# A change to a kernel

A Trainium2 kernel in raw Bass. Each change is traced through the code before it is run; then its result is given, and at the end why.

## The inputs

From the reference program:

~~~python
kernel_name = 'mk_xattn_seq_d2_seqx_r4_78b9ad'
~~~

The reference program's inputs, by name, type and shape:

~~~text
x: float32 [16, 128, 512]
ctx_2048: float32 [16, 128, 512]
L0_xattn_ln1_w: float32 [512]
L0_xattn_ln1_b: float32 [512]
L0_xattn_ln2_w: float32 [512]
L0_xattn_ln2_b: float32 [512]
L0_xattn_maa_x: float32 [512]
L0_xattn_maa_w1: float32 [512, 160]
L0_xattn_maa_w2: float32 [5, 32, 512]
L0_xattn_maa_stack: float32 [5, 512]
L0_xattn_time_decay: float32 [512]
L0_xattn_decay_w1: float32 [512, 64]
L0_xattn_decay_w2: float32 [64, 512]
L0_xattn_faaaa: float32 [32, 16]
L0_xattn_Wr: float32 [512, 512]
L0_xattn_Wk: float32 [512, 512]
L0_xattn_Wv: float32 [512, 512]
L0_xattn_Wg: float32 [512, 512]
L0_xattn_Wo: float32 [512, 512]
L0_xattn_gn_w: float32 [512]
L0_xattn_gn_b: float32 [512]
L0_xattn_ffn_maa_k: float32 [512]
L0_xattn_ffn_maa_r: float32 [512]
L0_xattn_ffn_Wk: float32 [512, 512]
L0_xattn_ffn_Wr: float32 [512, 512]
L0_xattn_ffn_Wv: float32 [512, 512]
L1_xattn_ln1_scale: float32 [512]
L1_xattn_ln1_offset: float32 [512]
L1_xattn_wq1: float32 [512, 2048]
L1_xattn_bq1: float32 [2048]
L1_xattn_wk1: float32 [512, 2048]
L1_xattn_bk1: float32 [2048]
L1_xattn_wv1: float32 [512, 2048]
L1_xattn_bv1: float32 [2048]
L1_xattn_wo1: float32 [2048, 512]
L1_xattn_bo1: float32 [512]
L1_xattn_bias_k1: float32 [1, 1, 16, 128]
L1_xattn_bias_v1: float32 [1, 1, 16, 128]
L1_xattn_ln2_scale: float32 [512]
L1_xattn_ln2_offset: float32 [512]
L1_xattn_wq2: float32 [512, 2048]
L1_xattn_bq2: float32 [2048]
L1_xattn_wk2: float32 [512, 2048]
L1_xattn_bk2: float32 [2048]
L1_xattn_wv2: float32 [512, 2048]
L1_xattn_bv2: float32 [2048]
L1_xattn_wo2: float32 [2048, 512]
L1_xattn_bo2: float32 [512]
L1_xattn_bias_k2: float32 [1, 1, 16, 128]
L1_xattn_bias_v2: float32 [1, 1, 16, 128]
L1_xattn_ln_mlp_scale: float32 [512]
L1_xattn_ln_mlp_offset: float32 [512]
L1_xattn_w_fc1: float32 [512, 2048]
L1_xattn_b_fc1: float32 [2048]
L1_xattn_w_fc2: float32 [2048, 512]
L1_xattn_b_fc2: float32 [512]
~~~

## The kernel

This version passes the check below. Parts that the changes do not touch are left out, as marked.

~~~python
import math
from contextlib import ExitStack
import numpy as np
import concourse.bass as bass
from concourse import mybir
ALU = mybir.AluOpType
ACT = mybir.ActivationFunctionType
AX = mybir.AxisListType.X
F32 = mybir.dt.float32
FR = mybir.dt.float32r
P = 128
B, L, E = 16, 128, 512
EC = E // P
NQ = B // 4
QT = 4 * L
HS = 16
EPS = 1e-5
NH, KD = 16, 128
F = 2048
SCALE = float(KD) ** -0.5
LORA = 32
# ... lines 22 to 24 left out
VEC = {n: i * EC for i, n in enumerate(VEC_NAMES)}
NV = len(VEC_NAMES) * EC
class Steps:
    def __init__(self, engine, sem, base=0):
        self.engine, self.sem, self.base, self.n = engine, sem, base, 0
    def link(self, instruction):
        self.n += 1
        instruction.then_inc(self.sem, 1)
        self.engine.wait_ge(self.sem, self.base + self.n)
# ... lines 34 to 43 left out
        ins = v.bn_aggr(mv[:, b, :], stats[:, b, :])
    ins.then_inc(stats_ready, 1)
def layernorm_dve(v, x4, xn4, stats, mv, std, rstd, bn_done, stats_ready, std_ready, xn0_ready, n, link):
    layernorm_stats(v, x4, stats, mv, rstd, bn_done, stats_ready, n)
    v.wait_ge(std_ready, n + 1)
    link(v.reciprocal(rstd[:, :], std[:, :]))
    for b in range(4):
        v.tensor_scalar(xn4[:, b, :], x4[:, b, :], mv[:, b, 0:1], rstd[:, b:b + 1], ALU.subtract,
                        ALU.mult).then_inc(xn0_ready, 1)
def time_mix(nc, io, x2, common):
    MIX = [None, 1, 2, 0, 3, 4]
    STEPS = 32
    with ExitStack() as ctx:
        def sb(n, s, d=F32):
            return ctx.enter_context(nc.sbuf_tensor("tm_" + n, s, d))
# ... lines 59 to 63 left out
        def ps(n, s):
            return ctx.enter_context(nc.psum_tensor("tm_" + n, s, F32))
        def sem(n):
            return ctx.enter_context(nc.semaphore("tm_" + n))
        vec, ident, eps, xq, xres, raw = [common[n] for n in ("vec", "ident", "eps", "xq", "xres", "raw")]
# ... lines 69 to 85 left out
        stats = sb("stats", [P, 4, 6])
        mv = sb("mv", [P, 4, 2])
        std = sb("std", [P, 4])
        rstd = sb("rstd", [P, 4])
# ... lines 90 to 112 left out
        first_in, const_in = sem("first_in"), sem("const_in")
        wv_in, wkr_in, spread_in, late_in = sem("wv_in"), sem("wkr_in"), sem("spread_in"), sem("late_in")
        w_hi_ready, w_ready = sem("w_hi_ready"), sem("w_ready")
        x_in = [sem("x_in%d" % b) for b in range(2)]
        s0_in, res_in, res_added = sem("s0_in"), sem("res_in"), sem("res_added")
        x2_out, cm_first_in = common["x2_out"], common["cm_first_in"]
        ready, pad_ready = sem("ready"), sem("pad_ready")
        ln_step, stats_ready, std_ready, xn0_ready = sem("ln_step"), sem("stats_ready"), sem("std_ready"), sem("xn0_ready")
        xnT_full, xn_ready, sx_ready = sem("xnT_full"), sem("xn_ready"), sem("sx_ready")
# ... lines 122 to 149 left out
        FIRST = (("vec", vec), ("ident", ident), ("prev1", prev), ("lora1", lora1), ("dec1", dec1))
        N_FIRST = 16 * len(FIRST)
# ... lines 152 to 156 left out
        def _(sp):
            def load_x(q, b):
                sp.dma_start(xq[:, b, :], io["x"][bass.ds(q * 4 + b, 1)].rearrange("a t e -> (a t) e")).then_inc(x_in[b // 3], 16)
            for b in range(4):
                load_x(0, b)
            for name, tile in FIRST:
                sp.dma_start(tile[:], io[name]).then_inc(first_in, 16)
            sp.dma_start(wv[:], io["l0w"][0]).then_inc(wv_in, 16)
            sp.dma_start(raw_lora2, io["lora2r"][:, 0:4, :]).then_inc(spread_in, 16)
            sp.dma_start(raw_lora2_last, io["lora2r"][:, 4:5, :]).then_inc(spread_in, 16)
            for name, tile in CONSTS:
                sp.dma_start(tile[:], io[name]).then_inc(const_in, 16)
            def store(q):
                sp.wait_ge(res_added, q * 4 + 4)
                sp.dma_start(x2[bass.ds(q * 4, 4)].rearrange("b t e -> t b e"), xres[:]).then_inc(x2_out, 16)
            def load_rows(q):
                sp.wait_ge(xn0_ready, q * 4)
# ... lines 174 to 185 left out
            for q in range(NQ):
                sp.wait_ge(x2_out, q * 16 + 16)
                sp.dma_start(xres[:], io["x"][bass.ds(q * 4, 4)].rearrange("b t e -> t b e")).then_inc(res_in, 16)
                if q < NQ - 2:
                    load_rows(q + 2)
                if q < NQ - 1:
# ... lines 192 to 198 stand in the diff
                sp.dma_start((wv, wk, wr)[w], io["l0w"][5 + w]).then_inc(cm_first_in, 16)
            store(NQ - 1)
        @block.gpsimd
        def _(gp):
            gp.memset(eps[:], EPS).then_inc(ready, 1)
# ... lines 204 to 209 left out
            def receptance_key(q, f):
# ... lines 211 to 218 left out
                gp.tensor_tensor(quad3(h5[:]), quad3(rr[:, f, :]), kk[:, f, :, 1:L + 1], ALU.mult).then_inc(rk_ready, 1)
            def value_lo(q, c):
                gp.wait_ge(v_hi_ready, q * 3 + c)
                gp.tensor_tensor(quad3(v_lo[:, c % 2, :]), vv[:, c, :, 0:L], quad3(v_hi[:, c % 2, :]), ALU.subtract).then_inc(v_split_ready, 1)
            def bonus(q, f):
# ... lines 224 to 226 left out
                gp.tensor_tensor(quad3(bb[:, f % 2, :]), quad3(ew[:]), vv[:, f, :, 1:L + 1], ALU.mult).then_inc(bonus_used, 1)
            def gate_mix(q, c):
                gp.wait_ge(xg_mixed, q * 4 + (c + 1))
                gp.tensor_tensor(xg[:, c, :], xg[:, c, :], sx[:, c, :], ALU.mult).then_inc(xg_ready, 1)
                gp.wait_ge(xg_ready, q * 8 + (2 * c + 1))
                gp.tensor_tensor(quad3(xg[:, c, :]), quad3(xg[:, c, :]), xn[:, c, :, 1:L + 1], ALU.add).then_inc(xg_ready, 1)
            def add_bonus(q, f):
                gp.wait_ge(att_ready, q * 4 + (f + 1))
                gp.wait_ge(bonus_used, q * 8 + (f * 2 + 2 if f < 3 else 6))
                gp.tensor_tensor(h5[:], h5[:], bb[:, f % 2, :], ALU.add).then_inc(bonus_used, 1)
            gp.wait_ge(w_ready, 1)
            gp.memset(wd[:], 0.0).then_inc(ready, 1)
            for q in range(NQ):
# ... lines 240 to 257 left out
                for t in range(STEPS):
# ... lines 259 to 262 left out
                    gp.tensor_tensor(prod[t % 4], state[t % 2], rr[:, g:g + 1, :].broadcast_to([P, 2, QT]), ALU.mult).then_inc(rs_ready, 1)
# ... lines 264 to 274 left out
        def _(act):
            def roots(q):
                act.wait_ge(stats_ready, q + 1)
                act.activation(std[:, :], mv[:, :, 1], ACT.Sqrt, bias=eps[:]).then_inc(std_ready, 1)
            def norm_apply(q, b):
                if b == 0:
                    act.wait_ge(ln_step, q * 6 + 6)
                act.activation(xa[:, b, :], xq[:, b, :], ACT.Identity, bias=shiftb[:, b:b + 1],
                               scale=rstd[:, b:b + 1]).then_inc(xn0_ready, 1)
            def normalised(q, c):
                act.wait_ge(xnT_full, q * 4 + (c + 1))
                act.activation(xn[:, c, :, 1:L + 1], quad3(xnT[c]), ACT.Identity,
                               bias=vec[:, VEC["ln1_b"] + c:VEC["ln1_b"] + c + 1],
# ... lines 288 to 319 left out
            def body(q, first, last=False):
# ... lines 321 to 357 left out
                def gate_mix(c):
# ... lines 359 to 362 left out
                    act.activation(xg[:, c, :], mx[1][:], ACT.Identity, bias=vec[:, s:s + 1]).then_inc(xg_mixed, 1)
# ... lines 364 to 372 left out
                if first:
                    act.wait_ge(const_in, N_CONST)
# ... lines 375 to 377 left out
                for t in range(STEPS):
# ... lines 379 to 383 left out
                    for f in range(EC):
# ... lines 385 to 401 left out
                        if not last and t == (20, 22, 24, 28)[f]:
                            norm_apply(q + 1, f)
                    if not last and t == 15:
                        roots(q + 1)
            def joint(q):
# ... lines 407 to 410 left out
                attended(q, 3)
                square(q, 3)
                deviation(q, 3)
# ... lines 414 to 419 stand in the diff
            roots(0)
            for b in range(4):
                norm_apply(0, b)
            act.wait_ge(first_in, N_FIRST)
# ... lines 424 to 428 left out
            with act.Fori(1, NQ - 1) as q:
                body(q, False)
                joint(q)
            body(NQ - 1, False, True)
            closing(NQ - 1)
        @block.vector
        def _(v):
            def norm_stats(q, b):
                if b == 0:
                    v.wait_ge(x_in[0], q * 48 + 48)
                elif b == 3:
                    v.wait_ge(x_in[1], q * 16 + 16)
                v.bn_stats(stats[:, b, :], xq[:, b, :]).then_inc(ln_step, 1)
            def norm_gather(q):
                v.wait_ge(ln_step, q * 6 + 4)
                v.memset(rstd[:, :], 1.0)
                for b in range(4):
                    ins = v.bn_aggr(mv[:, b, :], stats[:, b, :])
                ins.then_inc(stats_ready, 1)
            def norm_scale(q):
                v.wait_ge(std_ready, q + 1)
                v.reciprocal(rstd[:, :], std[:, :]).then_inc(ln_step, 1)
            def norm_shift(q):
                v.wait_ge(ln_step, q * 6 + 5)
                v.scalar_tensor_tensor(out=shiftb[:, :], in0=mv[:, :, 0], scalar=-1.0, in1=rstd[:, :],
                                       op0=ALU.mult, op1=ALU.mult).then_inc(ln_step, 1)
            def shift(q):
# ... lines 456 to 459 left out
                for c in range(EC):
                    v.wait_ge(xn_ready, q * 4 + (c + 1))
                    v.tensor_tensor(quad3(sx[:, c, :]), xn[:, c, :, 0:L], xn[:, c, :, 1:L + 1], ALU.subtract).then_inc(sx_ready, 1)
                    m = VEC["maa_x"] + c
                    v.wait_ge(sx_ready, q * 5 + (c + 2))
                    v.scalar_tensor_tensor(out=quad3(xf[:, c, :]), in0=quad3(sx[:, c, :]), scalar=vec[:, m:m + 1],
                                           in1=xn[:, c, :, 1:L + 1], op0=ALU.mult, op1=ALU.add).then_inc(xf_ready, 1)
            def mix(q, j, c, first=False):
# ... lines 468 to 472 left out
                v.scalar_tensor_tensor(out=mx[n % 2][:], in0=mx[n % 2][:], scalar=vec[:, s:s + 1],
                                       in1=sx[:, c, :], op0=ALU.add, op1=ALU.mult).then_inc(mx_scaled, 1)
                v.wait_ge(mx_scaled, q * 16 + own)
                tile = (xf, xv, xk, xr)[j - 1]
                v.tensor_tensor(quad3(tile[:, c, :]), quad3(mx[n % 2][:]), xn[:, c, :, 1:L + 1], ALU.add).then_inc(xf_ready, 1)
# ... lines 478 to 480 left out
            def hidden_lo(q):
                v.wait_ge(hl_hi, q * 2 + 1)
                v.tensor_tensor(h5_split[:, 1, :], h5[:], h5_split[:, 0, :], ALU.subtract).then_inc(hl_lo, 1)
# ... lines 484 to 489 left out
            def gated(q, f):
# ... lines 491 to 493 left out
                b_ = VEC["gn_b"] + f
                v.wait_ge(g_ready, q * 4 + (f + 1))
                v.wait_ge(y_ready, q * 8 + (2 * f + 1))
                v.scalar_tensor_tensor(out=vv[:, f, :, 1:L + 1], in0=quad3(gn[f][:]), scalar=vec[:, b_:b_ + 1],
                                       in1=quad3(gg[:, f, :]), op0=ALU.add, op1=ALU.mult).then_inc(y_ready, 1)
            def residual(q):
                v.wait_ge(res_in, q * 16 + 16)
                for b in range(4):
                    v.wait_ge(wo_full, q * 4 + (b + 1))
                    v.tensor_tensor(xres[:, b, :], xres[:, b, :], vb[:, b, :], ALU.add).then_inc(res_added, 1)
            def body(q, first, last=False):
# ... lines 505 to 513 left out
                for t in range(STEPS):
# ... lines 515 to 520 left out
                    v.tensor_tensor(pair4, pair4, kk[:, g:g + 1, :, 0:L].broadcast_to([P, 2, 4, L]), ALU.mult).then_inc(scanned, 1)
# ... lines 522 to 524 left out
                    for d in range(2):
                        v.tensor_tensor_scan(state[t % 2][:, d, :], wd[:, g].rearrange("p b t -> p (b t)"), pair[:, d, :], 0.0,
                                             ALU.mult, ALU.add).then_inc(scanned, 1)
# ... lines 528 to 536 left out
            def joint(q):
                more = q + 2 < NQ
                if more:
                    norm_stats(q + 2, 0)
                    norm_stats(q + 2, 1)
# ... lines 542 to 545 left out
                if more:
                    norm_stats(q + 2, 2)
                    norm_stats(q + 2, 3)
                    norm_gather(q + 2)
# ... lines 550 to 554 left out
                    mix(q + 1, 1, c)
                mixes(q + 1, 2)
                for c in range(EC):
# ... lines 558 to 565 stand in the diff
            v.memset(std[:], 1.0)
            for b in range(4):
                norm_stats(0, b)
            norm_gather(0)
            norm_scale(0)
            norm_shift(0)
            v.wait_ge(first_in, N_FIRST)
            shift(0)
            v.wait_ge(const_in, N_CONST)
            for f in range(EC):
                u = VEC["faaaa"] + f
                v.tensor_scalar(head_sum_u[:, f, :], head_sum[:], vec[:, u:u + 1], None, ALU.mult)
# ... lines 578 to 580 left out
            v.tensor_tensor(lora2p[32:64, 0:4, :], raw_lora2[32:64], lora2p[32:64, 0:4, :], ALU.subtract)
            v.tensor_tensor(lora2p[32:64, 4:5, :], raw_lora2_last[32:64], lora2p[32:64, 4:5, :], ALU.subtract).then_inc(w_ready, 1)
# ... lines 583 to 587 left out
            for q in range(1, NQ - 1):
# ... lines 589 to 593 left out
        def _(pe):
# ... lines 595 to 603 left out
            def transposes(q, c):
                pe.wait_ge(xn0_ready, q * 4 + 4)
                for b in range(4):
                    ins = pe.transpose(xnT[c][:, b * P:(b + 1) * P], xa[:, b, c * P:(c + 1) * P], ident[:])
                ins.then_inc(xnT_full, 1)
            def lora(q, k, c):
                pe.wait_ge(xf_ready, q * 20 + (c + 1))
                rows = (P, LORA)[k]
# ... lines 612 to 885 left out
            pe.wait_ge(first_in, N_FIRST)
# ... lines 887 to 894 left out
def channel_mix(nc, io, x2, x3, common, early):
    with ExitStack() as ctx:
        def sb(n, s, d=F32):
            return ctx.enter_context(nc.sbuf_tensor("cm_" + n, s, d))
        def ps(n, s):
            return ctx.enter_context(nc.psum_tensor("cm_" + n, s, F32))
        def sem(n):
            return ctx.enter_context(nc.semaphore("cm_" + n))
        vec, ident, eps, prev, xq, xres = [common[n] for n in ("vec", "ident", "eps", "prev0", "xq", "xres")]
        gate, relu, gy = [common["raw"][:, j * EC:(j + 1) * EC, :] for j in range(3)]
# ... lines 905 to 907 left out
        stats = sb("stats", [P, 4, 6])
        mv = sb("mv", [P, 4, 2])
        std = sb("std", [P, 4])
        rstd = sb("rstd", [P, 4])
        lnx = sb("lnx", [P, 4, E])
# ... lines 913 to 916 left out
        x_lo = [sb("xk_lo", [P, EC, QT], FR), sb("xr_lo", [P, EC, QT], FR)]
        k2_hi = sb("k2_hi", [P, EC, QT], FR)
        k2_lo = sb("k2_lo", [P, EC, QT], FR)
# ... lines 920 to 926 stand in the diff
        ln_step, xnT_full, xn_ready, prev_ready = sem("ln_step"), sem("xnT_full"), sem("xn_ready"), sem("prev_ready")
        sx_ready, xf_ready, hi_ready, split_ready = sem("sx_ready"), sem("xf_ready"), sem("hi_ready"), sem("split_ready")
# ... lines 929 to 933 left out
        @block.sync
        def _(sp):
# ... lines 936 to 946 stand in the diff
                    sp.dma_start(early["sv"][:], io["wv"][0]).then_inc(early["wv_in"], 16)
                    sp.dma_start(early["hv"][:], io["head_vec"]).then_inc(early["const_in"], 16)
# ... lines 949 to 955 stand in the diff
        def _(gp):
            gp.memset(rest[:], 0.0).then_inc(x3_out, 16)
        @block.scalar
        def _(act):
            def split_w(j):
                act.wait_ge(first_in, N_FIRST)
                act.activation(w_hi[:, j], raw[j][:], ACT.Copy).then_inc(w_hi_ready, 1)
            def roots(q):
                act.wait_ge(stats_ready, q + 1)
                act.activation(std[:, :], mv[:, :, 1], ACT.Sqrt, bias=eps[:]).then_inc(std_ready, 1)
            def normalised(q):
                act.wait_ge(xnT_full, q + 1)
                for c in range(EC):
                    act.activation(xn[:, c, :, 1:L + 1], tr[:, c, :].rearrange("p (b t) -> p b t", b=4), ACT.Identity,
                                   bias=vec[:, VEC["ln2_b"] + c:VEC["ln2_b"] + c + 1],
                                   scale=vec[:, VEC["ln2_w"] + c:VEC["ln2_w"] + c + 1]).then_inc(xn_ready, 1)
# ... lines 972 to 982 left out
            def gates(q):
                for b in range(4):
# ... lines 985 to 991 stand in the diff
            mix_hi(0, 1)
# ... lines 993 to 999 stand in the diff
                mix_hi(q + 1, 0)
# ... lines 1001 to 1006 stand in the diff
                v.wait_ge(w_hi_ready, j + 1)
                v.tensor_tensor(w_lo[:, j], raw[j][:], w_hi[:, j], ALU.subtract).then_inc(w_ready, 1)
            def link(q):
                def step(ins):
# ... lines 1011 to 1022 stand in the diff
                for c in range(EC):
                    v.wait_ge(xn_ready, q * 4 + (c + 1))
                    v.tensor_tensor(sx[:, c, :].rearrange("p (b t) -> p b t", b=4), xn[:, c, :, 0:L],
                                    xn[:, c, :, 1:L + 1], ALU.subtract).then_inc(sx_ready, 1)
            def mix(q, j, name):
                for c in range(EC):
                    v.wait_ge(sx_ready, q * 4 + (c + 1))
                    m = VEC[name] + c
                    v.scalar_tensor_tensor(out=xf[j][:, c, :].rearrange("p (b t) -> p b t", b=4),
                                           in0=sx[:, c, :].rearrange("p (b t) -> p b t", b=4), scalar=vec[:, m:m + 1],
                                           in1=xn[:, c, :, 1:L + 1], op0=ALU.mult, op1=ALU.add).then_inc(xf_ready, 1)
                for c in range(EC):
                    v.wait_ge(hi_ready, q * 8 + (4 * j + c + 1))
                    v.tensor_tensor(x_lo[j][:, c, :], xf[j][:, c, :], x_hi[j][:, c, :], ALU.subtract).then_inc(split_ready, 1)
            def first_mix():
                v.tensor_copy(xn[:, :, :, 0], prev[:, :, 0:4]).then_inc(prev_ready, 1)
                v.wait_ge(prev_ready, 1)
                for c in range(EC + 1):
                    if c < EC:
                        v.wait_ge(xn_ready, c + 1)
                        v.tensor_tensor(sx[:, c, :].rearrange("p (b t) -> p b t", b=4), xn[:, c, :, 0:L],
                                        xn[:, c, :, 1:L + 1], ALU.subtract).then_inc(sx_ready, 1)
                        v.wait_ge(sx_ready, c + 1)
                        m = VEC["ffn_maa_k"] + c
                        v.scalar_tensor_tensor(out=xf[0][:, c, :].rearrange("p (b t) -> p b t", b=4),
                                               in0=sx[:, c, :].rearrange("p (b t) -> p b t", b=4), scalar=vec[:, m:m + 1],
                                               in1=xn[:, c, :, 1:L + 1], op0=ALU.mult, op1=ALU.add).then_inc(xf_ready, 1)
                    if c > 0:
                        v.wait_ge(hi_ready, c)
                        v.tensor_tensor(x_lo[0][:, c - 1, :], xf[0][:, c - 1, :], x_hi[0][:, c - 1, :], ALU.subtract).then_inc(split_ready, 1)
            def square(q):
                for c in range(EC):
                    v.wait_ge(relu_ready, q * 4 + (c + 1))
                    v.tensor_tensor(xf[0][:, c, :], relu[:, c, :], relu[:, c, :], ALU.mult).then_inc(k2_ready, 1)
                for c in range(EC):
                    v.wait_ge(k2_hi_ready, q * 4 + (c + 1))
                    v.tensor_tensor(k2_lo[:, c, :], xf[0][:, c, :], k2_hi[:, c, :], ALU.subtract).then_inc(k2_split_ready, 1)
            def add(q):
                v.wait_ge(res_in, q * 16 + 16)
                for b in range(4):
                    v.wait_ge(gate_ready, q * 4 + (b + 1))
                    v.wait_ge(y_full, q * 4 + (b + 1))
                    v.tensor_tensor(gy[:, b, :], gate[:, b, :], mm[:, b, :], ALU.mult).then_inc(gated, 1)
# ... lines 1066 to 1072 stand in the diff
            mix(0, 1, "ffn_maa_r")
# ... lines 1074 to 1080 stand in the diff
                mix(q + 1, 0, "ffn_maa_k")
# ... lines 1082 to 1095 stand in the diff
                    if read is not None:
                        pe.wait_ge(gated, read + (f + 1))
                    for c in range(EC):
# ... lines 1099 to 1102 left out
            def receptances(q):
                for b in range(4):
                    for c in range(EC):
                        pe.wait_ge(split_ready, q * 8 + (4 + c + 1))
                        ins = mm3(pe, tr[:, b, :], (x_hi[1][:, c, b * P:(b + 1) * P], x_lo[1][:, c, b * P:(b + 1) * P]),
                                  (w_hi[:, 1, c, :], w_lo[:, 1, c, :]), c == 0, c == EC - 1)
                    ins.then_inc(r_full, 1)
            def values(q):
                for b in range(4):
                    for c in range(EC):
                        pe.wait_ge(k2_split_ready, q * 4 + (c + 1 if b == 0 else 4))
# ... lines 1114 to 1120 stand in the diff
                pe.wait_ge(split_ready, c + 1)
                for f in range(EC):
                    ins = mm3(pe, mm[:, f, :], (w_hi[:, 0, c, f * P:(f + 1) * P], w_lo[:, 0, c, f * P:(f + 1) * P]),
                              (x_hi[0][:, c, :], x_lo[0][:, c, :]), c == 0, c == EC - 1)
                    if c == EC - 1:
                        ins.then_inc(k_full, 1)
            with pe.Fori(0, NQ - 1) as q:
# ... lines 1128 to 1134 stand in the diff
            receptances(NQ - 1)
            values(NQ - 1)
def cross_attend(nc, io, x3, out, common, early):
    HT = 8
    G = NH // 2
    KW = L + 1
# ... lines 1141 to 1147 stand in the diff
        def sb(n, s, d=F32):
            return ctx.enter_context(nc.sbuf_tensor("ca_" + n, s, d))
        def two(n, s):
            return (sb(n + "_hi", s, FR), sb(n + "_lo", s, FR))
        def sem(n):
            return ctx.enter_context(nc.semaphore("ca_" + n))
        vec, ident, eps = common["vec"], common["ident"], common["eps"]
        hv, sk, sv, bvr = early["hv"], early["sk"], early["sv"], early["bvr"]
# ... lines 1156 to 1158 left out
        xres = [common["raw"][:, 0:HT, :], early["ctx"]]
        lt = common["raw"][:, HT:HT + 4, :]
        stats = sb("stats", [P, 4, 6])
        mv = sb("mv", [P, 4, 2])
        std = sb("std", [P, 4])
        rstd = sb("rstd", [P, 4])
# ... lines 1165 to 1169 left out
        qT = [common["xres"][:, i, :] for i in range(2)]
        kT = [sb("k%d" % i, [P, 4, KW]) for i in range(2)]
        vT = [common["xq"][:, 2 * i:2 * i + 2, :].rearrange("p a (b m) -> p (a b) m", b=2) for i in range(2)]
        pr = [sb("pr%d" % i, [P, 4, KW]) for i in range(2)]
        pT = [common["xres"][:, 2 + i, :] for i in range(2)]
# ... lines 1175 to 1183 left out
        ps = ctx.enter_context(nc.psum_tensor("ca_ps", [P, 8, QT], F32))
        const_in, dv_in, wk_in, wv_in, c_in = [early[n] for n in ("const_in", "dv_in", "wk_in", "wv_in", "c_in")]
        x3_out = common["x3_out"]
        bo_in, dv_ready = sem("bo_in"), sem("dv_ready")
        x_in = [sem("x_in%d" % quad) for quad in range(2)]
        out_done = sem("out_done")
        c_hi, c_split = sem("c_hi"), sem("c_split")
# ... lines 1191 to 1197 stand in the diff
        q_full, k_full, v_full, o_full = sem("q_full"), sem("k_full"), sem("v_full"), sem("o_full")
        q_out, k_out, v_out, o_out, kcol = sem("q_out"), sem("k_out"), sem("v_out"), sem("o_out"), sem("kcol")
        sc_full, mx_done, max_done, exp_done = sem("sc_full"), sem("mx_done"), sem("max_done"), sem("exp_done")
# ... lines 1201 to 1206 left out
        class Unit:
            def __init__(self, h, st, g, quad):
                self.h, self.st, self.g, self.quad = h, st, g, quad
                self.n = g * 2 + ((h * 2 + st) * 16 + quad)
                self.wq = g + (h * 24 + st * 8)
                self.wkv = g + (h * 16 + st * 8)
                self.o = g * 2 + (h * 48 + st * 16 + quad)
                self.ln = (h * 3 + st) * 2 + quad
                self.last = isinstance(g, int) and (h, st, g, quad) == (1, 1, G - 1, 1)
# ... lines 1216 to 1256 left out
        def _(sp):
# ... lines 1258 to 1280 left out
            sp.wait_ge(x3_out, NQ * 16 + 16)
# ... lines 1282 to 1285 left out
            for h in range(2):
                for i in range(16):
# ... lines 1288 to 1295 left out
                    if more:
                        sp.wait_ge(wv_split, kv + 1)
                        sp.dma_start(sv[:], io["wv"][(kv + 1) % 16]).then_inc(wv_in, 16)
                        sp.wait_ge(dv_ready, kv + 1)
                        sp.dma_start(bvr[:], io["bvb"][(kv + 1) % 16]).then_inc(dv_in, 16)
# ... lines 1301 to 1303 left out
                    sp.dma_start(sk[:], io["wk"][(kv + 1) % 16]).then_inc(wk_in, 16)
# ... lines 1305 to 1325 left out
        def _(gp):
            def value_bias(i):
                gp.wait_ge(dv_in, 16 * (i + 1))
                if i > 0:
                    gp.wait_ge(v_out, i * 4)
# ... lines 1331 to 1336 stand in the diff
            value_bias(0)
            gp.wait_ge(bo_in, 16)
            for h in range(2):
# ... lines 1340 to 1350 left out
        def _(act):
# ... lines 1352 to 1357 left out
            def query_out(C, hd, bank):
                act.wait_ge(q_full, C.n * 2 + (hd + 1))
                wait_apart(act)
                act.activation(qT[hd][:], ps[:, bank, :], ACT.Identity, bias=head_col(C, "bq", hd)).then_inc(q_out, 1)
            def key_out(C, hd):
                act.wait_ge(k_full, C.n * 2 + (hd + 1))
                wait_apart(act)
                act.activation(kT[hd][:, :, 0:L].rearrange("p b (j s) -> p b s j", s=TB), ps[:, BANK_K, :].rearrange("p (b s j) -> p b s j", b=4, j=4), ACT.Identity,
                               bias=head_col(C, "bk", hd)).then_inc(k_out, 1)
            def exps(A, hd):
                act.wait_ge(max_done, A.n * 2 + (hd + 1))
                for b in range(4):
                    o = (b % 2) * KW
                    ins = act.activation(pr[hd][:, b, :], ps[:, BANK_SC + b // 2, o:o + KW], ACT.Exp,
                                         bias=nbs[hd][:, b:b + 1], scale=SCALE, accum_out=sms[hd][:, b:b + 1])
                ins.then_inc(exp_done, 1)
            def context_hi(A, hd):
                act.wait_ge(pv_full, A.n * 2 + (hd + 1))
# ... lines 1376 to 1388 stand in the diff
                        act.wait_ge(lh_dve, ln * 2 + (c + 1))
                    else:
                        act.wait_ge(lh_act, ln * 2 + (c - 1))
                    act.activation(h2[0][:, c, quad * QT:(quad + 1) * QT], lt[:, c, :], ACT.Copy).then_inc(h_hi, 1)
# ... lines 1393 to 1396 left out
            def first():
                C = Unit(0, 0, 0, 0)
                split_one(wk, sk, wk_in, wk_hi, 0)
                act.wait_ge(c_in[0], 16)
# ... lines 1401 to 1414 stand in the diff
                exps(A, 0)
                key_out(C, 0)
                split_one(wo, so, wo_in, wo_hi, C.wq)
                exps(A, 1)
                key_out(C, 1)
                roots(C.ln)
                split_one(wk, sk, wk_in, wk_hi, C.wkv + 1)
                context_hi(A, 0)
                context_hi(A, 1)
                norm_hi(C.ln, C.st, 1)
# ... lines 1425 to 1428 left out
            def slot(A, C):
                exps(A, 0)
                query_out(C, 0, BANK_Q)
                if C.quad == 0:
                    split_one(wv, sv, wv_in, wv_hi, C.wkv)
# ... lines 1434 to 1475 left out
            def gelus(M, k):
# ... lines 1477 to 1480 left out
                act.activation(gelu[:, k, :], ps[:, M.banks[k], :], ACT.Gelu,
                               bias=hv[:, bass.ds(M.g * 2 + (10 * NH + k), 1)]).then_inc(gelu_ready, 1)
# ... lines 1483 to 1514 left out
        def _(v):
            def split_q(i, k):
                v.wait_ge(wq_hi, i * 2 + (k + 1))
                v.tensor_tensor(wq[1][:, :, k * P:(k + 1) * P], sq[:, :, k * P:(k + 1) * P], wq[0][:, :, k * P:(k + 1) * P],
                                ALU.subtract).then_inc(wq_split, 1)
            def split_one(w, raw, w_hi, w_split, i):
                v.wait_ge(w_hi, i + 1)
                v.tensor_tensor(w[1][:], raw[:], w[0][:], ALU.subtract).then_inc(w_split, 1)
            def value_out(C, i):
                v.wait_ge(v_full, C.n * 2 + (i + 1))
                v.wait_ge(dv_ready, C.wkv + 1)
                v.tensor_tensor(vT[C.quad][:, 2 * i:2 * i + 2, :], ps[:, BANK_O + i, :].rearrange("p (b m) -> p b m", b=2),
                                dv[:].rearrange("p (a m) -> p a m", a=1).broadcast_to([P, 2, 256]), ALU.subtract).then_inc(v_out, 1)
            def key_col(C, hd):
                v.wait_ge(k_full, C.n * 2 + (hd + 1))
                col = (C.st * 5 + HV["bias_k"]) * NH + hd
                v.tensor_scalar(kT[hd][:, :, L:KW], hv[:, bass.ds(C.g * 2 + col, 1)].rearrange("p (a b) -> p a b", b=1).broadcast_to([P, 4, 1]),
                                1.0, None, ALU.mult).then_inc(kcol, 1)
            def row_max(A, hd):
                v.wait_ge(sc_full, A.n * 2 + (hd + 1))
                sc = ps[:, BANK_SC:BANK_SC + 2, 0:2 * KW].rearrange("p a (b k) -> p a b k", b=2)
                v.tensor_reduce(mxs[hd][:].rearrange("p (a b) -> p a b", a=2), sc, AX, ALU.max).then_inc(mx_done, 1)
                v.wait_ge(mx_done, A.n * 2 + (hd + 1))
                v.tensor_scalar(nbs[hd][:], mxs[hd][:], -SCALE, None, ALU.mult).then_inc(max_done, 1)
            def normalise(A, hd):
# ... lines 1540 to 1542 left out
                v.tensor_tensor(pr[hd][:, :, 0:L], pr[hd][:, :, 0:L],
                                rss[hd][:].rearrange("p (a b) -> p a b", b=1).broadcast_to([P, 4, L]), ALU.mult).then_inc(norm_done, 1)
# ... lines 1545 to 1547 left out
            def context_lo(A, hd):
                v.wait_ge(ct_hi, A.n * 2 + (hd + 1))
                v.scalar_tensor_tensor(out=cT[hd][1][:], in0=ps[:, CTX_BANKS[hd], :], scalar=head_col(A, "bias_v", hd),
                                       in1=cT[hd][0][:], op0=ALU.add, op1=ALU.subtract).then_inc(ct_split, 1)
            def add_output(U, b):
                v.wait_ge(bo_added, U.ln + 1)
                v.wait_ge(o_full, U.o * 4 + (b + 1))
                v.tensor_tensor(xres[U.h][:, U.quad * 4 + b, :], xres[U.h][:, U.quad * 4 + b, :], ps[:, BANK_O + b % 2, :],
                                ALU.add).then_inc(o_out, 1)
            def batch_stats(h, quad, batches):
# ... lines 1558 to 1564 stand in the diff
                ins.then_inc(stats_ready, 1)
            def norm_stats(ln, h, quad):
# ... lines 1567 to 1575 stand in the diff
                    v.tensor_scalar(lt[:, b, :], xres[h][:, quad * 4 + b, :], mv[:, b, 0:1], rstd[:, b:b + 1], ALU.subtract,
                                    ALU.mult).then_inc(xn0_ready, 1)
            def norm_lo(ln, st, quad, U, added=0):
# ... lines 1579 to 1585 stand in the diff
                    v.wait_ge(h_hi, ln * 4 + (c + 1))
                    v.tensor_tensor(h2[1][:, c, quad * QT:(quad + 1) * QT], lt[:, c, :], h2[0][:, c, quad * QT:(quad + 1) * QT],
                                    ALU.subtract).then_inc(h_split, 1)
            def ctx_lo(n):
                v.wait_ge(c_hi, n + 4)
                quad = n % 2
                v.tensor_tensor(c2[1][:, :, quad * QT:(quad + 1) * QT], xres[1][:, quad * 4:quad * 4 + 4, :],
                                c2[0][:, :, quad * QT:(quad + 1) * QT], ALU.subtract).then_inc(c_split, 1)
            def first():
                C = Unit(0, 0, 0, 0)
                split_one(wk, sk, wk_hi, wk_split, 0)
                for c in range(EC):
# ... lines 1598 to 1615 stand in the diff
                if C.h == 1 and C.st == 0:
                    v.wait_ge(x_in[1], 32)
                if C.st == 1:
# ... lines 1619 to 1626 left out
                norm_apply(C.ln, C.h, 1)
# ... lines 1628 to 1632 left out
                norm_lo(C.ln, C.st, 1, A)
# ... lines 1634 to 1766 left out
        def _(pe):
# ... lines 1768 to 1815 left out
            def outputs(U, lhs, w, values=None, batches=range(4)):
                pe.wait_ge(wo_split, w + 1)
                for b in batches:
                    if values is not None and b < 2:
                        pe.wait_ge(v_out, values + (b - 1))
                    if b > 0 or not (isinstance(U.g, int) and U.o == 0):
                        pe.wait_ge(o_out, U.o * 4 + (b - 1))
                    for k in range(2):
                        if values is not None and b == 0:
                            pe.wait_ge(ct_split, U.n * 2 + (k + 1))
                        ins = mm3(pe, ps[:, BANK_O + b % 2, :], [t[:, b * L:(b + 1) * L] for t in lhs[k]],
# ... lines 1827 to 1830 left out
            def norm_transpose(ln, queries, keys):
                pe.wait_ge(q_out, queries)
                pe.wait_ge(k_out, keys)
                for b in range(4):
                    pe.wait_ge(xn0_ready, ln * 4 + (b + 1))
                    for c in range(EC):
                        ins = pe.transpose(ps[:, LN_BANKS[c], b * P:(b + 1) * P], lt[:, b, c * P:(c + 1) * P], ident[:])
# ... lines 1838 to 1843 stand in the diff
                key(C, 1)
# ... lines 1845 to 1851 stand in the diff
            def passing(A, C):
                scores(A, 0)
                pe.wait_ge(q_out, C.n * 2)
# ... lines 1855 to 1862 left out
                norm_transpose(C.ln, C.n * 2, C.n * 2 + 2)
# ... lines 1864 to 1866 left out
            def second(A, C):
                if C.h == 1 and C.st == 0:
# ... lines 1869 to 1933 left out
            def mlp_last(B, C):
                if C is not None:
                    pe.wait_ge(gelu_ready, B.m * 2 + 2)
                    norm_transpose(C.ln, C.n * 2, C.n * 2 + 2)
# ... lines 1938 to 1941 left out
            whole(pe, first, second, slot, turn, mlp_turn, mlp_second, mlp_slot, mlp_last)
def build(nc, io, out):
    x2 = nc.dram_tensor("x2_dram", (B, L, E), F32, kind="Internal").ap()
    x3 = nc.dram_tensor("x3_dram", (B, L, E), F32, kind="Internal").ap()
    with ExitStack() as whole:
        def sb(n, s, d=F32):
            return whole.enter_context(nc.sbuf_tensor(n, s, d))
        def sem(n):
            return whole.enter_context(nc.semaphore(n))
        common = {"vec": sb("vec", [P, NV]), "ident": sb("ident", [P, P]), "eps": sb("eps", [P, 1]),
                  "prev0": sb("prev0", [P, EC, B]), "xq": sb("xq", [P, 4, E]), "xres": sb("xres", [P, 4, E]),
                  "raw": sb("raw", [P, 3 * EC, E]), "cm_first_in": sem("cm_first_in"),
                  "x2_out": sem("x2_out"), "x3_out": sem("x3_out")}
        time_mix(nc, io, x2, common)
# ... lines 1956 to 1962 stand in the diff
    return np.ascontiguousarray(a.reshape(-1, EC, P).transpose(2, 0, 1).reshape(P, -1))
def w_tiles(w, m):
    k, n = w.shape
    return np.ascontiguousarray(w.reshape(k // P, P, n // m, m).transpose(2, 1, 0, 3))
def layouts(i):
# ... lines 1968 to 1976 left out
    a["vec"] = vec_table(np.stack(vecs))
    a["ident"] = np.eye(P, dtype=np.float32)
# ... lines 1979 to 2028 left out
~~~

## The check

Each version is built for the chip and then run in the instruction-level simulator with its race detector on. The run must end, and the outputs must be finite and agree with the reference within bounds. A version can fail by a data race, a semaphore race, a deadlock, NaN or inf, wrong values, a read of memory that it has not written, or a refusal by the build. The simulator fills memory that was never written with NaN and refuses most reads of bytes that still belong to an earlier tile. The race detector takes semaphore waits and drains, with what follows from them, as order. Queue order serves between TensorE's matmuls and transposes, except in the row-tile case below; on another engine it does not order a compute instruction's write after an earlier compute instruction's read, whatever the distance. It also counts as data races, when nothing orders them, two engines on one PSUM bank and 32-partition quadrant, reads included; two matmuls from different row tiles of one tiling mode into one bank and quadrant; and two Pool instructions in which different Q7 cores both read or both write the same 16 partitions, the cores being counted from each operand's start partition. A wait on an engine's compute instruction covers its earlier compute instructions. Most reads of SBUF or PSUM bytes last written under another tensor's name are refused, padding included.

## Change 1, to the kernel above

~~~diff
--- before.py
+++ after.py
@@ -192,7 +192,7 @@
                     load_states(q + 1)
                     store(q)
             sp.wait_ge(xn0_ready, NQ * 4)
-            sp.dma_start(xq[:], x2[0:4].rearrange("b t e -> t b e")).then_inc(cm_first_in, 16)
+            sp.dma_start(xq[:], x2[0:4].rearrange("b t e -> t b e")).then_inc(x_in[0], 16)
             sp.dma_start(common["prev0"][:], io["prev0"]).then_inc(cm_first_in, 16)
             for w, (full, count) in enumerate(((v_full, NQ * 4), (k_full, NQ * 4), (r_full, NQ * 4))):
                 sp.wait_ge(full, count)
@@ -414,6 +414,7 @@
                 front(q + 1, False)
             def closing(q):
                 attended(q, 3)
+                roots(NQ)
                 square(q, 3)
                 deviation(q, 3)
             act.wait_ge(ready, 1)
@@ -558,8 +559,19 @@
                     if c == 3:
                         residual(q)
                     mix(q + 1, 3, c)
+            def next_rows():
+                v.wait_ge(x_in[0], NQ * 48 + 16)
+                for b in range(4):
+                    v.bn_stats(stats[:, b, :], xq[:, b, :]).then_inc(ln_step, 1)
+                norm_gather(NQ)
+                norm_scale(NQ)
+                v.wait_ge(ln_step, NQ * 6 + 5)
+                for b in range(4):
+                    v.tensor_scalar(xq[:, b, :], xq[:, b, :], mv[:, b, 0:1], rstd[:, b:b + 1], ALU.subtract,
+                                    ALU.mult).then_inc(cm_first_in, 1)
             def closing(q):
                 gated(q, 2)
+                next_rows()
                 inverse(q, 3)
                 gated(q, 3)
                 residual(q)
@@ -920,7 +932,7 @@
         tr = ps("tr", [P, 4, QT])
         mm = ps("mm", [P, 4, QT])
         first_in, x2_out, x3_out = common["cm_first_in"], common["x2_out"], common["x3_out"]
-        N_FIRST = 16 * 5
+        N_FIRST = 16 * 4 + 4
         w_hi_ready, w_ready = sem("w_hi_ready"), sem("w_ready")
         x_in, res_in, added = sem("x_in"), sem("res_in"), sem("added")
         bn_done, stats_ready, std_ready, xn0_ready = sem("bn_done"), sem("stats_ready"), sem("std_ready"), sem("xn0_ready")
@@ -936,11 +948,16 @@
             sp.wait_ge(x2_out, NQ * 16 + 16)
             def load_and_store(q, more):
                 if more:
-                    sp.wait_ge(xn0_ready, q * 4 + 4)
+                    if isinstance(q, int):
+                        sp.wait_ge(xnT_full, 1)
+                    else:
+                        sp.wait_ge(xn0_ready, q * 4)
                     sp.dma_start(xq[:], x2[bass.ds(q * 4 + 4, 4)].rearrange("b t e -> t b e")).then_inc(x_in, 16)
                 sp.wait_ge(x3_out, q * 16 + 16)
                 sp.dma_start(xres[:], x2[bass.ds(q * 4, 4)].rearrange("b t e -> t b e")).then_inc(res_in, 16)
                 if not more:
+                    sp.wait_ge(xn0_ready, q * 4)
+                    sp.dma_start(xq[:], x3[0:4].rearrange("b t e -> t b e")).then_inc(x_in, 16)
                     sp.dma_start(early["ctx"][:, 0:4, :], io["ctxT"][:, :, 0:QT]).then_inc(early["c_in"][0], 16)
                     sp.dma_start(early["ctx"][:, 4:8, :], io["ctxT"][:, :, QT:2 * QT]).then_inc(early["c_in"][1], 16)
                     sp.dma_start(early["sk"][:], io["wk"][0]).then_inc(early["wk_in"], 16)
@@ -949,7 +966,8 @@
                     sp.dma_start(early["bvr"][:], io["bvb"][0]).then_inc(early["dv_in"], 16)
                 sp.wait_ge(added, q * 4 + 4)
                 sp.dma_start(x3[bass.ds(q * 4, 4)].rearrange("b t e -> t b e"), xres[:]).then_inc(x3_out, 16)
-            with sp.Fori(0, NQ - 1) as q:
+            load_and_store(0, True)
+            with sp.Fori(1, NQ - 1) as q:
                 load_and_store(q, True)
             load_and_store(NQ - 1, False)
         @block.gpsimd
@@ -985,7 +1003,6 @@
                     act.wait_ge(r_full, q * 4 + (b + 1))
                     act.activation(gate[:, b, :], tr[:, b, :], ACT.Sigmoid).then_inc(gate_ready, 1)
             split_w(0)
-            roots(0)
             normalised(0)
             mix_hi(0, 0)
             split_w(1)
@@ -993,7 +1010,7 @@
             split_w(2)
             act.wait_ge(w_ready, 3)
             with act.Fori(0, NQ - 1) as q:
-                roots(q + 1)
+                roots(q)
                 square(q)
                 gates(q)
                 normalised(q + 1)
@@ -1001,6 +1018,7 @@
                 mix_hi(q + 1, 1)
             square(NQ - 1)
             gates(NQ - 1)
+            roots(NQ - 1)
         @block.vector
         def _(v):
             def split_w(j):
@@ -1011,12 +1029,12 @@
                     ins.then_inc(ln_step, 1)
                     v.wait_ge(ln_step, q + 1)
                 return step
-            def norm(q, first=False):
-                if first:
-                    v.wait_ge(first_in, N_FIRST)
-                else:
-                    v.wait_ge(x_in, q * 16)
+            def norm(q):
+                v.wait_ge(x_in, q * 16 + 16)
                 layernorm_dve(v, xq, lnx, stats, mv, std, rstd, bn_done, stats_ready, std_ready, xn0_ready, q, link(q))
+            def next_rows():
+                v.wait_ge(x_in, NQ * 16)
+                layernorm_dve(v, xq, xq, stats, mv, std, rstd, bn_done, stats_ready, std_ready, early["xn0_ready"], NQ - 1, link(NQ - 1))
             def shift(q):
                 v.tensor_copy(xn[:, :, :, 0], prev[:, :, bass.ds(q * 4, 4)]).then_inc(prev_ready, 1)
                 v.wait_ge(prev_ready, q + 1)
@@ -1066,7 +1084,7 @@
                     v.wait_ge(gated, q * 4 + (b + 1))
                     v.tensor_tensor(xres[:, b, :], xres[:, b, :], gy[:, b, :], ALU.add).then_inc(added, 1)
             v.memset(std[:], 1.0)
-            norm(0, True)
+            v.wait_ge(first_in, N_FIRST)
             split_w(0)
             first_mix()
             split_w(1)
@@ -1074,7 +1092,7 @@
             split_w(2)
             with v.Fori(0, NQ - 1) as q:
                 v.wait_ge(xnT_full, q + 1)
-                norm(q + 1)
+                norm(q)
                 square(q)
                 shift(q + 1)
                 v.wait_ge(k2_split_ready, q * 4 + 4)
@@ -1082,14 +1100,15 @@
                 add(q)
                 mix(q + 1, 1, "ffn_maa_r")
             square(NQ - 1)
+            next_rows()
             add(NQ - 1)
         @block.tensor
         def _(pe):
-            def transpose(q):
-                for b in range(4):
-                    pe.wait_ge(xn0_ready, q * 4 + (b + 1))
+            def transpose(rows, ready, counts):
+                for b in range(4):
+                    pe.wait_ge(ready, counts[b])
                     for c in range(EC):
-                        ins = pe.transpose(tr[:, c, b * P:(b + 1) * P], lnx[:, b, c * P:(c + 1) * P], ident[:])
+                        ins = pe.transpose(tr[:, c, b * P:(b + 1) * P], rows[:, b, c * P:(c + 1) * P], ident[:])
                 ins.then_inc(xnT_full, 1)
             def keys(q, read=None):
                 for f in range(EC):
@@ -1114,7 +1133,7 @@
                         ins = mm3(pe, mm[:, b, :], (k2_hi[:, c, b * P:(b + 1) * P], k2_lo[:, c, b * P:(b + 1) * P]),
                                   (w_hi[:, 2, c, :], w_lo[:, 2, c, :]), c == 0, c == EC - 1)
                     ins.then_inc(y_full, 1)
-            transpose(0)
+            transpose(xq, first_in, [N_FIRST] * 4)
             pe.wait_ge(xn_ready, 4)
             pe.wait_ge(w_ready, 1)
             for c in range(EC):
@@ -1128,7 +1147,7 @@
                 pe.wait_ge(w_ready, 2)
                 receptances(q)
                 pe.wait_ge(gate_ready, q * 4 + 4)
-                transpose(q + 1)
+                transpose(lnx, xn0_ready, [q * 4 + b + 1 for b in range(4)])
                 pe.wait_ge(w_ready, 3)
                 values(q)
                 keys(q + 1, q * 4)
@@ -1141,7 +1160,7 @@
     BANK_Q, BANK_K, BANK_O, BANK_SC = 0, 1, 2, 5
     CTX_BANKS = (7, 4)
     TB = 32
-    LN_BANKS = (0, 1, 5, 6)
+    LN_BANKS, FIRST_BANKS = (0, 1, 5, 6), (0, 4, 5, 6)
     FC_BANKS = ((4, 7), (5, 6))
     HV = {"bq": 0, "bk": 1, "bias_k": 3, "bias_v": 4}
     with ExitStack() as ctx:
@@ -1191,7 +1210,7 @@
         wq_in, wo_in = sem("wq_in"), sem("wo_in")
         wq_hi, wk_hi, wv_hi, wo_hi = sem("wq_hi"), sem("wk_hi"), sem("wv_hi"), sem("wo_hi")
         wq_split, wk_split, wv_split, wo_split = sem("wq_split"), sem("wk_split"), sem("wv_split"), sem("wo_split")
-        bn_done, stats_ready, std_ready, xn0_ready = sem("bn_done"), sem("stats_ready"), sem("std_ready"), sem("xn0_ready")
+        bn_done, stats_ready, std_ready, xn0_ready = sem("bn_done"), sem("stats_ready"), sem("std_ready"), early["xn0_ready"]
         rstd_done, lnT_full, lh_dve, lh_act, h_hi, h_split = (sem("rstd_done"), sem("lnT_full"), sem("lh_dve"), sem("lh_act"),
                                                               sem("h_hi"), sem("h_split"))
         bo_added = sem("bo_added")
@@ -1331,6 +1350,8 @@
                 gp.tensor_tensor(dv[:], bvr[:, 0, :], bvr[:, 1, :], ALU.subtract).then_inc(dv_ready, 1)
             def add_bo(h, st, quad):
                 gp.wait_ge(xn0_ready, ((h * 3 + st) * 2 + quad) * 4 + 4)
+                if h == 0 and st == 0 and quad == 0:
+                    gp.wait_ge(x_in[0], 16)
                 for b in range(quad * 4, quad * 4 + 4):
                     ins = gp.tensor_tensor(xres[h][:, b, :], xres[h][:, b, :], bo[:, st, :], ALU.add)
                 ins.then_inc(bo_added, 1)
@@ -1376,13 +1397,13 @@
                 wait_apart(act)
                 act.activation(cT[hd][0][:], ps[:, CTX_BANKS[hd], :], ACT.Identity, bias=head_col(A, "bias_v", hd)).then_inc(ct_hi, 1)
             def roots(ln):
-                act.wait_ge(stats_ready, ln + 1)
+                act.wait_ge(stats_ready, ln)
                 act.activation(std[:, :], mv[:, :, 1], ACT.Sqrt, bias=eps[:]).then_inc(std_ready, 1)
             def norm_hi(ln, st, quad):
                 act.wait_ge(lnT_full, ln + 1)
                 for c in (2, 3):
                     w, b_ = VEC["s%d" % (st + 1)] + c, VEC["o%d" % (st + 1)] + c
-                    act.activation(lt[:, c, :], ps[:, LN_BANKS[c], :], ACT.Identity, bias=vec[:, b_:b_ + 1],
+                    act.activation(lt[:, c, :], ps[:, (LN_BANKS if ln else FIRST_BANKS)[c], :], ACT.Identity, bias=vec[:, b_:b_ + 1],
                                    scale=vec[:, w:w + 1]).then_inc(lh_act, 1)
                 for c in range(EC):
                     if c < 2:
@@ -1401,14 +1422,13 @@
                 for c in range(EC):
                     act.activation(c2[0][:, c, 0:QT], xres[1][:, c, :], ACT.Copy).then_inc(c_hi, 1)
                 split_one(wv, sv, wv_in, wv_hi, 0)
+                norm_hi(0, 0, 0)
                 act.wait_ge(const_in, 16)
                 key_out(C, 0)
-                roots(0)
                 key_out(C, 1)
                 split_q(0, 0)
                 split_q(0, 1)
                 ctx_hi(1)
-                norm_hi(0, 0, 0)
                 query_out(C, 0, BANK_Q)
                 query_out(C, 1, BANK_K)
             def second(A, C):
@@ -1558,7 +1578,7 @@
                 for b in batches:
                     v.bn_stats(stats[:, b, :], xres[h][:, quad * 4 + b, :]).then_inc(bn_done, 1)
             def joined_stats(ln):
-                v.wait_ge(bn_done, ln * 4 + 4)
+                v.wait_ge(bn_done, ln * 4)
                 v.memset(rstd[:, :], 1.0)
                 for b in range(4):
                     ins = v.bn_aggr(mv[:, b, :], stats[:, b, :])
@@ -1567,9 +1587,9 @@
                 batch_stats(h, quad, range(4))
                 joined_stats(ln)
             def norm_apply(ln, h, quad):
-                v.wait_ge(std_ready, ln + 1)
+                v.wait_ge(std_ready, ln)
                 v.reciprocal(rstd[:, :], std[:, :]).then_inc(rstd_done, 1)
-                v.wait_ge(rstd_done, ln + 1)
+                v.wait_ge(rstd_done, ln)
                 if ln > 0:
                     v.wait_ge(h_split, ln * 4)
                 for b in range(4):
@@ -1579,7 +1599,7 @@
                 v.wait_ge(lnT_full, ln + 1)
                 for c in (0, 1):
                     w, b_ = VEC["s%d" % (st + 1)] + c, VEC["o%d" % (st + 1)] + c
-                    v.tensor_scalar(lt[:, c, :], ps[:, LN_BANKS[c], :], vec[:, w:w + 1], vec[:, b_:b_ + 1], ALU.mult, ALU.add).then_inc(lh_dve, 1)
+                    v.tensor_scalar(lt[:, c, :], ps[:, (LN_BANKS if ln else FIRST_BANKS)[c], :], vec[:, w:w + 1], vec[:, b_:b_ + 1], ALU.mult, ALU.add).then_inc(lh_dve, 1)
                 for c in range(EC):
                     if U is not None and c >= added:
                         add_output(U, c)
@@ -1598,18 +1618,15 @@
                     v.wait_ge(c_hi, c + 1)
                     v.tensor_tensor(c2[1][:, c, 0:QT], xres[1][:, c, :], c2[0][:, c, 0:QT], ALU.subtract).then_inc(c_split, 1)
                 split_one(wv, sv, wv_hi, wv_split, 0)
-                v.wait_ge(x_in[0], 16)
-                norm_stats(0, 0, 0)
+                norm_lo(0, 0, 0, None)
                 v.wait_ge(const_in, 16)
                 key_col(C, 0)
-                norm_apply(0, 0, 0)
                 key_col(C, 1)
                 split_q(0, 0)
                 split_q(0, 1)
                 ctx_lo(1)
                 value_out(C, 0)
                 value_out(C, 1)
-                norm_lo(0, 0, 0, None)
                 v.wait_ge(x_in[1], 16)
             def second(A, C):
                 row_max(A, 0)
@@ -1838,6 +1855,11 @@
                 ins.then_inc(lnT_full, 1)
             def first():
                 C = Unit(0, 0, 0, 0)
+                pe.wait_ge(xn0_ready, 4)
+                for b in range(4):
+                    for c in range(EC):
+                        ins = pe.transpose(ps[:, FIRST_BANKS[c], b * P:(b + 1) * P], common["xq"][:, b, c * P:(c + 1) * P], ident[:])
+                ins.then_inc(lnT_full, 1)
                 for c in range(EC):
                     pe.wait_ge(c_split, c + 1)
                     key(C, 0, (c,))
@@ -1845,7 +1867,6 @@
                 value(C, 0, 0)
                 value(C, 1, 0)
                 pe.wait_ge(const_in, 16)
-                norm_transpose(0, 0, 2)
                 query(C, 0, BANK_Q)
                 query(C, 1, BANK_K)
                 pe.wait_ge(c_split, 5)
@@ -1956,7 +1977,8 @@
         early = {"hv": sb("ca_hv", [P, 11 * NH]), "ctx": sb("ca_xres1", [P, 8, E]), "sk": sb("ca_sk", [P, EC, 256]),
                  "sv": sb("ca_sv", [P, EC, 256]), "bvr": sb("ca_bvr", [P, 2, 256]),
                  "c_in": [sem("c_in%d" % quad) for quad in range(2)],
-                 "wk_in": sem("wk_in"), "wv_in": sem("wv_in"), "dv_in": sem("dv_in"), "const_in": sem("const_in")}
+                 "wk_in": sem("wk_in"), "wv_in": sem("wv_in"), "dv_in": sem("dv_in"), "const_in": sem("const_in"),
+                 "xn0_ready": sem("ca_xn0_ready")}
         channel_mix(nc, io, x2, x3, common, early)
         cross_attend(nc, io, x3, out, common, early)
 def vec_table(a):
~~~

### Trace

1. Hunks in order.
- Time-mix SP: the `xq` load of `x2[0:4]` now increments `x_in[0]`.
- Act `closing`: adds `roots(NQ)`.
- Vector: adds `next_rows()`, which uses `stats`, `mv`, `rstd` and in-place `xq`, and adds 4 to `cm_first_in`.
- `N_FIRST` becomes 68.
- Channel-mix SP: new waits before the `xq` loads, a last load of `x3[0:4]`, and trip 0 peeled.
- Channel-mix Act: `roots` shifts by one.
- Channel-mix vector: `norm(q)` shifts by one, and a `next_rows` signals `early["xn0_ready"]`.
- Channel-mix PE: `transpose(rows, ready, counts)`.
- Cross: `FIRST_BANKS` (0,4,5,6), counts lowered by one norm, `add_bo` waits for `x_in[0]`, `first()` is reordered on three engines, and one semaphore moves to `early`.

2. Time-mix `x_in[0]`. Three of four batches per quad increment it, so it stands at 4*48 = 192. The new DMA brings 208, which is `NQ * 48 + 16`. SP issues it after `xn0_ready` 16, so every `norm_apply` read of `xq` is over. Those reads waited for `ln_step` 24, which covers `bn_stats` and `norm_shift`. The DRAM source was written by `store(0)`. SP's loop has waited for `x2_out` up to 64 by then, and the expected zero-trip value of 16 is met in the passing code, so stores 0 to 2 have landed.

3. Time-mix `next_rows` counts. `ln_step` is 24 and four `bn_stats` make 28, which is what `norm_gather(4)` waits for. `bn_aggr` raises `stats_ready` to 5, and `roots(4)` waits for 5 and raises `std_ready` to 5. `norm_scale(4)` makes `ln_step` 29, which is `NQ * 6 + 5`. Does anything overwrite `rstd` or `mv` under a reader? Act's reads of both precede `xn0_ready` 16, which precedes the DMA the vector waits for. `std` is rewritten by Act after the `ln_step` 24 wait in `norm_apply(3, 0)`, so `reciprocal(3)` has finished. The in-place write on `xq` follows waits that cover `bn_stats`.

4. Can this stall? Act runs `attended(3)`, `roots(4)`, `square(3)`, `deviation(3)`; the vector runs `gated(2)`, `next_rows`, `inverse(3)`. Nothing printed makes `attended(3)` need `inverse(3)`. SP's waits before the DMA concern only `x2_out` 64 and `xn0_ready` 16. No cycle appears.

5. `cm_first_in` gets 16 for `prev0`, 48 for three weights and 4 from the vector: 68. Every printed waiter asks for the full total, so no partial sum can satisfy one. `x3_out` already mixes a compute increment with DMAs.

6. Channel-mix `xq`. Trip 0: PE transposes `xq` after 68, SP waits for `xnT_full` 1, loads rows 4..7, `x_in` = 16, and `norm(0)` waits for 16. Trip 1: SP waits for `xn0_ready` 4, giving `x_in` 32. Trip 2: it waits for 8, giving 48. Last: it waits for `x3_out` 64 (stores 0..2) and `xn0_ready` 12, loads `x3[0:4]`, giving 64, and `next_rows` waits for 64. All agree.

7. Channel-mix `lnx`, `rstd`. `norm(q)` follows `xnT_full` q+1, so the transpose that read `lnx` is done, and for q≥1 that transpose waited for the previous `tensor_scalar`s. PE then waits for `q*4+b+1`, which `norm(q)` produces. In the last `next_rows`, the `x_in` 64 wait passes through `xn0_ready` 12, covering the readers of `rstd` and `mv`. `link(3)` waits for `ln_step` 4, the fourth reciprocal. Act's `roots(3)` comes after `gates(3)`, which needs PE and `add(2)`, not `add(3)`. No hang.

8. The memset of `std` precedes the first `bn_aggr`, so `stats_ready` 1 orders Act's write after it. `layernorm_stats` is partly left out; its argument n is 3 here and consecutive.

9. Cross counts. `xn0_ready` starts at 4 from channel mix. For ln = 1: `bn_done` 4, `stats_ready` 1, `std_ready` 1, `rstd_done` 1, `xn0_ready` 5..8. All match the lowered constants. `ln` is a Python integer (h, st and quad are Python integers), so `LN_BANKS if ln` picks properly.

10. PSUM in `first()`. PE fills 0, 4, 5, 6, then keys go to 1 and values to 2 and 3. The vector reads 0 and 4, Act reads 5 and 6. Query writes bank 0 with operands that need `h_split` after those reads. ln = 1 transposes wait for `xn0_ready`, which follows `h_split` 4. Context bank 4 comes later too. No shared bank is in use at once.

11. Order in `first()`. Act: wk, ctx, wv, `norm_hi(0)`, `key_out`. Vector: wk, ctx, wv, `norm_lo(0)`, `key_col`. PE's `transpose` runs first, so `lnT_full` 1 comes free of keys. Act's wait for `lh_dve` is met by `norm_lo`, whose wait for `h_hi` is met by Act. No cycle.

12. Reused bytes. `vT` lies on `xq`; `value_out` comes after `norm_lo`'s `lnT_full` wait, so PE has read it. `lt` lies on `gy`, which `add(3)` uses after the early signal. Is that ordered? The blocks already reuse freed tensors with no semaphore (`v.memset(std[:], 1.0)` opens channel mix), so engine work is separated between blocks; `lt` is safe on that footing.

13. `qT` lies on `common["xres"]`, read by the last x3 store, a DMA that engine separation need not cover. Formerly `query_out` followed `x_in[0]`. That link is gone from the norm path. What remains is `q_full`, then `wq_split`, then `wq_in`, and SP's first load of `sq` is in lines left out. If it is issued after the `x3_out` wait, the order stands. `wait_apart` is unseen as well. This stays open.

14. `add_bo(0,0,0)`: its old order after the row load came through the vector's norm; the new `gp.wait_ge(x_in[0], 16)` replaces that. The second increment of `x_in[0]` (h = 1) is issued in unseen lines. The vector's own wait for `x_in[1]` 16 at the end of `first` implies those loads come later than `first`.

15. Weighing: counts, banks and values all close. The riskiest new access is Act's `query_out` write of `qT` against the last x3 store. No printed line closes it; only the unseen placement of the `sq` load or `wait_apart` could. Nothing printed shows a definite fault, so the forecast is a pass, with a data race as the main alternative.

Verdict before the run: it passes the check (chance of passing: 60 in 100).

### Result

The version passed the check. It also gave the right result on a Trainium2 chip.

## Why change 1 passed

A near version failed with a semaphore race:

~~~text
SemaphoreRace: PE (I-5269) waits for semaphore $100 cm_first_in >= 65, which can be met part-way through SP (I-115) (incremented it to 16), SP (I-117) (incremented it to 32), SP (I-119) (incremented it to 48), SP (I-121) (incremented it to 64): on hardware the wait may pass before all of it has landed.
~~~

From that version to this one:

~~~diff
--- before.py
+++ after.py
@@ -1105,7 +1105,7 @@
         @block.tensor
         def _(pe):
-            def transpose(rows, ready, done):
-                for b in range(4):
-                    pe.wait_ge(ready, done + (b + 1))
+            def transpose(rows, ready, counts):
+                for b in range(4):
+                    pe.wait_ge(ready, counts[b])
                     for c in range(EC):
                         ins = pe.transpose(tr[:, c, b * P:(b + 1) * P], rows[:, b, c * P:(c + 1) * P], ident[:])
@@ -1134,5 +1134,5 @@
                                   (w_hi[:, 2, c, :], w_lo[:, 2, c, :]), c == 0, c == EC - 1)
                     ins.then_inc(y_full, 1)
-            transpose(xq, first_in, N_FIRST - 4)
+            transpose(xq, first_in, [N_FIRST] * 4)
             pe.wait_ge(xn_ready, 4)
             pe.wait_ge(w_ready, 1)
@@ -1148,5 +1148,5 @@
                 receptances(q)
                 pe.wait_ge(gate_ready, q * 4 + 4)
-                transpose(lnx, xn0_ready, q * 4)
+                transpose(lnx, xn0_ready, [q * 4 + b + 1 for b in range(4)])
                 pe.wait_ge(w_ready, 3)
                 values(q)
~~~

The easiest place to break was `cm_first_in`. It now collects two kinds of increment: 16 from each of four SP DMAs (`prev0` and three weights, 64 in all) and 1 from each of four vector `tensor_scalar`s on `xq`. The total is 68, `N_FIRST = 16 * 4 + 4`. PE's first transpose waits with `transpose(xq, first_in, [N_FIRST] * 4)`, so all four batches ask for 68 and no smaller set of increments meets the wait.

The near version passed `N_FIRST - 4` and `done + (b + 1)`, hence waits of 65, 66, 67 and 68. The message names the first, `cm_first_in >= 65`. With the four vector increments in, 61 of the 64 DMA counts suffice, so a DMA may still be unfinished.

The rule comes from the message: a wait may not be met part-way through a DMA's increment. The DMA page in the Trainium skill supports it, since a DMA's 16 arrives as separate counts and only the full count means landed. By arithmetic 65 still implies one vector increment, as DMAs give at most 64, so row 0 was likely ready. The wait was ambiguous about the DMAs; harm on a chip is not run.

The `lnx` waits keep their values: `q * 4 + b + 1` equals `q * 4 + (b + 1)`, on a semaphore that only compute increments.

The trace in hindsight. Step 5 decided it: 16 + 48 + 4 = 68, and "Every printed waiter asks for the full total", which is exactly what the near version broke. Its counts, and those of steps 2, 3, 6, 7 and 9, recount correctly.

Step 14 is false in "implies those loads come later than `first`": `x_in` is indexed by quad, so a wait for `x_in[1]` 16 shows only that one quad-1 load has landed and says nothing about the h = 1 loads.

Step 4 is too narrow in "concern only `x2_out` 64 and `xn0_ready` 16": `store(q)` in SP's loop also waits for `res_added`, up to 12, which `residual(2)` supplies before the vector's `closing`, so no cycle follows.

Step 12 rested on a guess about separation between blocks. Step 10 rested on the unprinted body of `query`, and step 13 on the unprinted `sq` load and `wait_apart`. The pass settles steps 12 and 13 for the checker: it found no race on `lt` or `qT`. Which lines order them stays unseen.

To carry over. When a compute instruction's increments join a semaphore that DMAs also raise, recompute every wait on it and require the full total, unless each increment left out is ordered after the wait or after the increments it counts; a threshold such as total minus 3 can be met while a DMA is part-way.
